# A change to a kernel

A Trainium2 kernel in raw Bass. Each change is traced through the code before it is run; then its result is given, and at the end why.

## The inputs

From the reference program:

~~~python
kernel_name = 'mk_metaformer_d1_conv_nchw2048_r4_ada68d'
_drawn_inputs = setup_inputs
def setup_inputs(seed: int=0):
    np.random.seed(seed)
    _w = jnp.asarray
    def _rec_inputs():
        import jax
        import jax.numpy as jnp
        _gk = jax.random.key(seed)
        x = -7.109e-05 + 0.9999 * jax.random.normal(jax.random.fold_in(_gk, 1), (8, 512, 16, 16), jnp.float32)
        return x
    x = _rec_inputs()
    def _L0_conv_setup():
        import jax, jax.numpy as jnp
        import numpy as np
        BN_EPS = 1e-05
        key = jax.random.key(seed)
        k1, k2 = jax.random.split(key)
        B, C, H, W = (8, 512, 16, 16)
        x = jax.random.normal(k1, (B, C, H, W), dtype=jnp.float32)
        cfc_w = jax.random.normal(k2, (C, 3), dtype=jnp.float32) * 0.1
        bn_w = jnp.ones((C,), dtype=jnp.float32)
        bn_b = jnp.zeros((C,), dtype=jnp.float32)
        return {'x': x, 'cfc_w': cfc_w, 'bn_w': bn_w, 'bn_b': bn_b}
    _L0_conv_all = _L0_conv_setup()
    _L0_conv_in = {k: v for k, v in _L0_conv_all.items() if k in ('cfc_w', 'bn_w', 'bn_b')}
    del _L0_conv_all
    def _L0_ffn_setup():
        import jax, jax.numpy as jnp
        import numpy as np
        def _glu(x, wg, wu, wd):
            return jax.nn.silu(x @ wg) * (x @ wu) @ wd
        key = jax.random.key(seed)
        ks = jax.random.split(key, 8)
        B, S, H, I, E = (4, 512, 512, 512, 8)
        s = 0.02
        return {'hidden_states': jax.random.normal(ks[0], (B, S, H), jnp.float32), 'router_w': jax.random.normal(ks[1], (E, H), jnp.float32) * s, 'w1': jax.random.normal(ks[2], (E, H, I), jnp.float32) * s, 'v1': jax.random.normal(ks[3], (E, H, I), jnp.float32) * s, 'w2': jax.random.normal(ks[4], (E, I, H), jnp.float32) * s, 'shared_gate': jax.random.normal(ks[5], (I, H), jnp.float32) * s, 'shared_up': jax.random.normal(ks[6], (I, H), jnp.float32) * s, 'shared_down': jax.random.normal(ks[7], (H, I), jnp.float32) * s}
    _L0_ffn_all = _L0_ffn_setup()
    _L0_ffn_in = {k: v for k, v in _L0_ffn_all.items() if k in ('router_w', 'w1', 'v1', 'w2', 'shared_gate', 'shared_up', 'shared_down')}
    del _L0_ffn_all
    return {'x': x, 'L0_conv_cfc_w': _L0_conv_in['cfc_w'], 'L0_conv_bn_w': _L0_conv_in['bn_w'], 'L0_conv_bn_b': _L0_conv_in['bn_b'], 'L0_ffn_router_w': _L0_ffn_in['router_w'], 'L0_ffn_w1': _L0_ffn_in['w1'], 'L0_ffn_v1': _L0_ffn_in['v1'], 'L0_ffn_w2': _L0_ffn_in['w2'], 'L0_ffn_shared_gate': _L0_ffn_in['shared_gate'], 'L0_ffn_shared_up': _L0_ffn_in['shared_up'], 'L0_ffn_shared_down': _L0_ffn_in['shared_down']}
def setup_inputs(seed=0):
    import zlib
    import numpy as np
    out = dict(_drawn_inputs(seed))
    spreads = {'L0_conv_bn_w': (1.0, 0.6), 'L0_conv_bn_b': (0.0, 0.522)}
    factors = {'L0_ffn_router_w': 2.829, 'L0_ffn_w1': 2.685}
    for name, (base, spread) in spreads.items():
        noise = np.random.default_rng([zlib.crc32(name.encode()), seed]).standard_normal(out[name].shape)
        drawn = base * np.exp(spread * noise) if base else spread * noise
        out[name] = jnp.asarray(drawn.astype(out[name].dtype))
    for name, factor in factors.items():
        out[name] = (out[name] * factor).astype(out[name].dtype)
    return out
~~~

## The kernel

This version passes the check below. Parts that the changes do not touch are left out, as marked.

~~~python
from contextlib import ExitStack
import concourse.bass as bass
from concourse import mybir
F32 = mybir.dt.float32
F32R = mybir.dt.float32r
BF16 = mybir.dt.bfloat16
I32 = mybir.dt.int32
U32 = mybir.dt.uint32
ALU = mybir.AluOpType
ACT = mybir.ActivationFunctionType
AX_X = mybir.AxisListType.X
ds = bass.ds
P = 128
LN_C_EPS = 1e-6
# ... lines 15 to 17 left out
MEAN, STD, MAX = range(3)
GATE, UP, DOWN = range(3)
HI, LO = range(2)
# ... lines 21 to 27 stand in the diff
FLAG_COL, COLS = 12, 16
def program(nc, x_tok, conv_par, router, weights, xn_d, z_d, out):
    T, C = x_tok.shape
    B = 8
    TPB = T // B
    NT = T // P
    KC = C // P
    E = router.shape[1] // KC
    NSETS = weights.shape[0]
    NB = -(-(NT + E - 1) // RING) * RING
# ... lines 38 to 41 left out
    with ExitStack() as ctx:
        def sb(name, shape, dt=F32):
            return ctx.enter_context(nc.sbuf_tensor(name, shape, dt))
        def ps(name, shape, dt=F32):
            return ctx.enter_context(nc.psum_tensor(name, shape, dt))
        def sem(name):
            return ctx.enter_context(nc.semaphore(name))
        x_sb = sb("x_sb", [P, NT, C])
# ... lines 50 to 52 left out
        aring = sb("aring", [P, RING, C])
# ... lines 54 to 56 left out
        scratch = sb("scratch", [P, 2176])
        xg = aring
        zg = x_sb[:, 0:RING, :]
        ident = sb("ident", [P, P])
# ... lines 61 to 64 left out
        iota_f = sb("iota_f", [P, P])
# ... lines 66 to 71 left out
        par = sb("par", [P, KC * 5])
        rt = sb("rt", [P, KC, E])
        rhl = sb("rhl", [P, KC, 2, E], F32R)
# ... lines 75 to 80 stand in the diff
        U = sb("U", [P, B, KC, 3])
        U2 = aring[:, 3, 0:B * KC * 3].rearrange("p (b s) -> p b s", b=B)
        steps = sb("steps", [P, 2, SEARCH_STEPS])
        med = sb("med", [P, 16])
        medd = sb("medd", [P, B])
        zt = sb("zt", [P, B, KC])
# ... lines 87 to 93 left out
        eps_t = sb("eps_t", [P, 1])
        rtmp = diag[:, :, :].rearrange("p a c -> p (a c)")
        GU = ps("GU", [P, 4, C])
        th = ps("th", [P, C])
        tx = ps("tx", [P, C])
        yb = ps("yb", [P, C])
        ms = ps("ms", [P, C])
        x_in = [sem(f"x_in{b}") for b in range(B)]
        par_in = sem("par_in")
        rt_in = sem("rt_in")
# ... lines 104 to 106 left out
        t_norm = sem("t_norm")
        t_gated = sem("t_gated")
        t_x1 = sem("t_x1")
        t_bn = sem("t_bn")
# ... lines 111 to 115 left out
        consts = sem("consts")
        dv = sem("dv")
        pl = sem("pl")
        stats_a = sem("stats_a")
        rstd_a = sem("rstd_a")
        a_ready = sem("a_ready")
# ... lines 122 to 127 stand in the diff
        n_below = sem("n_below")
        medd_ready = sem("medd_ready")
        med_b = sem("med_b")
        z_ready = sem("z_ready")
        g_ready = sem("g_ready")
        diag_ready = sem("diag_ready")
        gate_bc = sem("gate_bc")
        gate_used = sem("gate_used")
        stats_b = sem("stats_b")
        rstd_b = sem("rstd_b")
        xn_ready = sem("xn_ready")
        xn_out = [sem(f"xn_out{u}") for u in range(RING)]
        tx_done = sem("tx_done")
        xhi = sem("xhi")
        xlo = sem("xlo")
        rhl_ready = sem("rhl_ready")
        logits = sem("logits")
        logits_used = sem("logits_used")
# ... lines 146 to 158 left out
        sel_ready = sem("sel_ready")
# ... lines 160 to 162 left out
        x1_kept = sem("x1_kept")
        xg_in = [sem(f"xg_in{u}") for u in range(RING)]
        zg_in = [sem(f"zg_in{u}") for u in range(RING)]
        o_out = [sem(f"o_out{u}") for u in range(RING)]
# ... lines 167 to 172 stand in the diff
            return wbuf[:, ds(q, 1), k, part, kc, :].rearrange("p a c -> p (a c)")
        def tile_of(buf, t):
            if isinstance(t, int):
                return buf[:, t, :]
            return buf[:, ds(t, 1), :].rearrange("p a c -> p (a c)")
        def table_entries(eng, c, cols):
# ... lines 179 to 181 left out
            _, got = nc.values_load_multi_w_load_instructions(row.rearrange("p b c -> p (b c)"), engines=[eng.engine])
# ... lines 183 to 233 left out
        def _(pool):
            n_own = [0]
            def own(ins):
                n_own[0] += 1
                ins.then_inc(pl, 1)
                pool.wait_ge(pl, n_own[0])
            bk = lambda row: cpow[:, row, :].rearrange("p (b k) -> p b k", b=B)
            pool.iota(iota_i[:, :], pattern=[[1, P]], base=0, channel_multiplier=0).then_inc(iotas, 1)
            pool.iota(pidx_i[:, :], pattern=[[0, 2]], base=0, channel_multiplier=1).then_inc(iotas, 1)
            pool.memset(cpow[:, 0, :], -0.5).then_inc(consts, 1)
            pool.memset(cpow[:, 1, :], 0.5).then_inc(consts, 1)
# ... lines 245 to 250 stand in the diff
            pool.memset(ident[:, :], 0.0).then_inc(pl, 1)
            pool.memset(sel8[:, :], 0.0).then_inc(pl, 1)
            pool.memset(bdiag[:, :, :], 1.0).then_inc(pl, 1)
            n_own[0] = 3
            own(pool.memset(upper[:, :], 1.0))
            pool.affine_select(out=ident[:, :], in_=ident[:, :], compare_op=ALU.not_equal, fill=1.0, base=0,
                               pattern=[[-1, P]], channel_multiplier=1).then_inc(consts, 1)
            pool.affine_select(out=sel8[:, :], in_=sel8[:, :], compare_op=ALU.not_equal, fill=1.0, base=0,
                               pattern=[[-TPART, B]], channel_multiplier=1).then_inc(consts, 1)
            pool.affine_select(out=upper[:, :], in_=upper[:, :], compare_op=ALU.is_gt, fill=0.0, base=0,
                               pattern=[[1, P]], channel_multiplier=-1).then_inc(consts, 1)
            own(pool.affine_select(out=bdiag[:, :, :], in_=bdiag[:, :, :], compare_op=ALU.is_ge, fill=0.0, base=0,
                                   pattern=[[-TPART, B], [0, TPART]], channel_multiplier=1))
# ... lines 264 to 286 stand in the diff
                                   ident[:, :].unsqueeze(1).to_broadcast([P, KC, P]),
                                   src.unsqueeze(2).to_broadcast([P, KC, P]), ALU.mult).then_inc(diag_ready, 1)
            def rstd_tile(t, u):
                pool.wait_ge(stats_b, t + 1)
                r = rsb[:, u:u + 1]
                pool.tensor_tensor(r, mvb[:, u, 1:2], eps_t[:, 0:1], ALU.add).then_inc(t_eps, 1)
                pool.wait_ge(t_eps, t + 1)
                pool.tensor_tensor(r, r, cpow[:, 0, 0:1], ALU.pow).then_inc(rstd_b, 1)
# ... lines 295 to 360 left out
                with pool.If(table_entries(pool, b, range(LAST_COL, LAST_COL + 1))[0] > 0):
                    stored(b)
        @block.scalar
# ... lines 364 to 373 stand in the diff
            def silu_gate(n, parity):
                act.wait_ge(g_done, n + 1)
                act.activation(sg[:, parity, :], gu(parity, GATE), ACT.Silu).then_inc(silu, 1)
# ... lines 377 to 401 stand in the diff
                    with act.If(due[k] > 0):
                        other, first, loaded = table_entries(act, c, range(OTHER_COL, LOADED_COL + 1))
                        act.wait_ge(w_in[k], loaded)
                        act.wait_ge(y_done if k == DOWN else u_done, first + NT)
# ... lines 406 to 411 left out
            def last(b, u, j, base):
# ... lines 413 to 417 left out
        def _(dve):
            n_own = [0]
            def own(ins):
                n_own[0] += 1
                ins.then_inc(dv, 1)
                dve.wait_ge(dv, n_own[0])
# ... lines 424 to 428 left out
            dve.tensor_scalar(i128[:, :], iota_f[:, 0:NT], float(P), None, ALU.mult).then_inc(dv, 1)
            dve.tensor_scalar(rev8[:, :], iota_f[:, 0:E], -1.0, float(E), ALU.mult, ALU.add).then_inc(dv, 1)
            n_own[0] += 2
            width = SEARCH_TO - SEARCH_FROM
            for i in range(SEARCH_STEPS):
                step = width / (TPART + 1) ** (i + 1)
                dve.memset(steps[:, 0, i:i + 1], step).then_inc(dv, 1)
# ... lines 436 to 444 stand in the diff
                    dve.bn_stats(bnst[:, h, :], x_sb[:, 2 * b + h, :]).then_inc(dv, 1)
                    n_own[0] += 1
                dve.wait_ge(dv, n_own[0])
                for h in range(2):
                    ins = dve.bn_aggr(mva[:, 2 * b + h, :], bnst[:, h, :])
                    if h == 0:
                        n_own[0] += 1
                        ins.then_inc(dv, 1)
# ... lines 453 to 491 stand in the diff
            dve.wait_ge(v_ready, 1)
            low, cnt, ind, thr, v1, c1, m2, cand = (med[:, i:i + 1] for i in range(8))
            junk = aring[:, 0:3, :].rearrange("p a c -> p (a c)")
# ... lines 495 to 519 left out
            own(dve.tensor_tensor(U2[:, :, :], Uf, cw, ALU.mult))
            own(dve.tensor_reduce(zt[:, :, :], U2[:, :, :].rearrange("p b (k s) -> p b k s", s=3), AX_X, ALU.add))
            bnw = par[:, 3 * KC:4 * KC].unsqueeze(1).to_broadcast([P, B, KC])
# ... lines 523 to 551 stand in the diff
                                  xT[:, slot, HI, :, :].bitcast(F32), ALU.subtract).then_inc(xlo, 1)
            def keep_logits(t, u):
                dve.wait_ge(logits, t + 1)
                dve.tensor_copy(lraw[:, t, :] if isinstance(t, int) else tile_of(lraw, t), th[:, 0:2 * E]).then_inc(logits_used, 1)
            def h_lo(n, parity):
                dve.wait_ge(hhi, n + 1)
                dve.tensor_tensor(hT[:, parity, LO, :, :], th[:, :].rearrange("p (k t) -> p k t", k=KC),
                                  hT[:, parity, HI, :, :].bitcast(F32), ALU.subtract).then_inc(hlo, 1)
            def gated(n, parity):
                dve.wait_ge(silu, n + 1)
                dve.wait_ge(u_done, n + 1)
                dve.tensor_tensor(sg[:, parity, :], sg[:, parity, :], gu(parity, UP), ALU.mult).then_inc(hid, 1)
            def add_shared(t):
# ... lines 565 to 584 stand in the diff
                    add_shared(n)
                    keep_logits(t, u)
# ... lines 587 to 596 left out
            rank = te(rtmp[:, 352:480])
            nblk, end, first = (rtmp[:, 480 + i * E:480 + (i + 1) * E] for i in range(3))
            first128 = rtmp[:, 504:512]
            cmp = rtmp[:, 512:640].rearrange("p (e t) -> p e t", e=E)
            slot = rtmp[:, 640:656]
            slot_i = rtmp[:, 656:688].bitcast(I32).rearrange("p (a t) -> p a t", a=2)
            slot_bj = rtmp[:, 688:720].rearrange("p (a t) -> p a t", a=2)
            nfield = 6
# ... lines 605 to 610 left out
            def choose():
                dve.wait_ge(logits_used, NT)
                own(dve.tensor_tensor(L, lraw[:, :, 0:E], lraw[:, :, E:2 * E], ALU.add))
                own(dve.tensor_reduce(mx, L, AX_X, ALU.max))
                dve.tensor_scalar(w_rt[:, :], mx, -1.0, None, ALU.mult).then_inc(w_ready, 1)
                own(dve.tensor_tensor(score, L, mx.unsqueeze(2).to_broadcast(inT), ALU.is_equal))
                rev = rev8[:, :].unsqueeze(1).to_broadcast(inT)
                own(dve.tensor_tensor(score, score, rev, ALU.mult))
                own(dve.tensor_reduce(best, score, AX_X, ALU.max))
                dve.tensor_tensor(onehot, best.unsqueeze(2).to_broadcast(inT), rev, ALU.is_equal).then_inc(onehot_ready, 1)
            def place():
# ... lines 622 to 635 left out
                own(dve.tensor_copy(slot_bj, slot_i))
                dve.tensor_tensor(inblk, iota_f[:, :].unsqueeze(1).to_broadcast([P, NT, P]),
# ... lines 638 to 643 stand in the diff
                own(dve.memset(field[:, :, 2], 1.0))
                own(dve.tensor_copy(field[:, :, 3], w_rt[:, :]))
                own(dve.tensor_tensor(wrest, w_rt[:, :], field[:, :, 3], ALU.subtract))
# ... lines 647 to 649 left out
                for f in range(nfield):
                    dve.tensor_tensor(sel[:, :, f, :], blk, field[:, :, f].unsqueeze(2).to_broadcast([P, NT, NB]),
                                      ALU.mult).then_inc(sel_ready, 1)
            def slot_tables():
                dve.wait_ge(slots_done, 1)
                S = ms[:, 136:136 + nfield * NB].rearrange("p (f b) -> p f b", f=nfield)
                tok, row, wgt = (slotinfo[:, i, :] for i in range(3))
                own(dve.tensor_copy(tok, S[:, 0, :]))
                own(dve.tensor_tensor(tok, tok, S[:, 1, :], ALU.add))
                dve.tensor_copy(tokidx[:, :], tok).then_inc(slots_ready, 1)
                own(dve.tensor_scalar(row, S[:, 2, :], -2.0 * T, 2.0 * T, ALU.mult, ALU.add))
                own(dve.tensor_tensor(row, row, tok, ALU.add))
                dve.tensor_copy(scatidx[:, :], row).then_inc(slots_ready, 1)
# ... lines 663 to 689 stand in the diff
                own(dve.tensor_copy(odd, ei))
                own(dve.tensor_scalar(ft[:, :, SLOT_COL], odd, -1.0, 1.0, ALU.mult, ALU.add))
                own(dve.tensor_copy(ft[:, :, OTHER_COL], odd))
# ... lines 693 to 698 left out
                own(dve.tensor_scalar(live, e_b, float(E - 1), None, ALU.is_lt))
                own(dve.tensor_scalar(nblk_b, nblk_b, 1.0, None, ALU.subtract))
                for k in range(3):
# ... lines 702 to 708 stand in the diff
                dve.tensor_copy(tab[0:1, 0:NB, OTHER_COL:FLAG_COL + 3], ft[:, :, OTHER_COL:FLAG_COL + 3]).then_inc(tables, 1)
            def next_set(c, due, ks):
                for k in ks:
                    with dve.If(due[k] > 0):
                        other, first, loaded, before = table_entries(dve, c, range(OTHER_COL, BEFORE_COL + 1))
                        dve.wait_ge(whi, before + (k + 4))
                        dve.wait_ge(wlo, before + (k + 3))
                        lo, hi = (wbuf[:, ds(other, 1), k, part, :, :].rearrange("p a k c -> p (a k) c") for part in (LO, HI))
                        dve.tensor_tensor(lo, wraw[:, k, :, :], hi.bitcast(F32), ALU.subtract).then_inc(wlo, 1)
            def add_routed(n, b, u, count):
                dve.wait_ge(y_done, n + 1)
# ... lines 720 to 740 stand in the diff
                x_lo(b + (NT + 2), u % 2)
                due = table_entries(dve, b + 1, range(FLAG_COL, FLAG_COL + 3))
# ... lines 743 to 745 left out
            def last(b, u, j, base):
# ... lines 747 to 750 left out
            groups(dve, step, last)
        @block.tensor
        def _(pe):
# ... lines 754 to 770 stand in the diff
            last.then_inc(v_ready, 1)
            for i in range(SEARCH_STEPS):
                pe.wait_ge(below, i + 1)
                pe.matmul(yb[:, 0:1], bdiag[:, :, :].rearrange("p b r -> p (b r)"), med[:, 2:3], start=True, stop=True).then_inc(n_below, 1)
            pe.wait_ge(medd_ready, 1)
            pe.matmul(yb[:, 8:8 + B], ones[:, :], medd[:, :], start=True, stop=True).then_inc(med_b, 1)
            def spread_gate(b, u):
                pe.wait_ge(diag_ready, b + 1)
                if not (isinstance(b, int) and b == 0):
                    pe.wait_ge(gate_used, 2 * b if isinstance(b, int) else b * 2)
                pe.matmul(ms[:, :], ones[:, :], diag[:, u, :], start=True, stop=True).then_inc(gate_bc, 1)
            def transpose_x(n, src):
                if not (isinstance(n, int) and n == 0):
                    pe.wait_ge(xlo, n)
                for k in range(KC):
                    last = pe.transpose(tx[:, k * P:(k + 1) * P], src[:, k * P:(k + 1) * P], ident[:, :])
                last.then_inc(tx_done, 1)
            def transpose_h(n, parity):
                pe.wait_ge(hid, n + 1)
                if not (isinstance(n, int) and n == 0):
                    pe.wait_ge(hlo, n)
                for k in range(KC):
                    last = pe.transpose(th[:, k * P:(k + 1) * P], sg[:, parity, k * P:(k + 1) * P], ident[:, :])
                last.then_inc(th_done, 1)
# ... lines 795 to 801 left out
            def gate_product(n, slot, parity, q, before):
                pe.wait_ge(wlo, before + 1)
                pe.wait_ge(xlo, n + 1)
                product(gu(parity, GATE), xT[:, slot], q, GATE).then_inc(g_done, 1)
            def up_product(n, slot, parity, q, before):
                pe.wait_ge(wlo, before + 2)
                product(gu(parity, UP), xT[:, slot], q, UP).then_inc(u_done, 1)
            def down_product(n, parity, q, before):
                pe.wait_ge(wlo, before + 3)
                pe.wait_ge(hlo, n + 1)
                if not (isinstance(n, int) and n == 0):
                    pe.wait_ge(y_used, n)
                product(yb[:, :], hT[:, parity], q, DOWN).then_inc(y_done, 1)
            def route(t, slot):
                pe.wait_ge(xlo, t + 1)
                if not (isinstance(t, int) and t == 0):
                    pe.wait_ge(logits_used, t)
                for kc in range(KC):
                    for lp in (HI, LO):
                        last = pe.matmul(th[:, 0:2 * E], xT[:, slot, lp, kc, :], rhl[:, kc, :, :].rearrange("p h e -> p (h e)"),
# ... lines 822 to 838 stand in the diff
                    gate_product(n + 1, (u + 1) % RING, (u + 1) % 2, 0, 0)
                    pe.wait_ge(logits_used, n + RING)
                    transpose_h(n, u % 2)
                    up_product(n + 1, (u + 1) % RING, (u + 1) % 2, 0, 0)
                    pe.wait_ge(xn_ready, n + RING + 1)
# ... lines 844 to 848 left out
            def rank():
                pe.wait_ge(onehot_ready, 1)
                oh = rtmp[:, 288:352].bitcast(BF16)
                pe.matmul(ms[:, 0:128], upper[:, :], oh, start=True, stop=False)
                for i in range(NT - 1):
                    pe.matmul(ms[:, (i + 1) * E:NT * E].rearrange("p (t e) -> p t e", e=E), ones_bf[:, :],
                              oh[:, i * E:(i + 1) * E].unsqueeze(1).to_broadcast([P, NT - 1 - i, E]),
                              start=False, stop=(i == NT - 2))
                for i in range(NT):
                    last = pe.matmul(ms[:, 128:136], ones_bf[:, :], oh[:, i * E:(i + 1) * E], start=(i == 0), stop=(i == NT - 1))
                last.then_inc(rank_done, 1)
            def fill_slots():
                nf = 6
                inblk = scratch[:, 0:NT * P // 2].bitcast(BF16).rearrange("p (t s) -> p t s", s=P)
                sel = scratch[:, 1024:1024 + NT * nf * NB // 2].bitcast(BF16).rearrange("p (t n) -> p t n", t=NT)
                pe.wait_ge(sel_ready, 1 + nf)
# ... lines 865 to 885 stand in the diff
                q, ready, q_after, ready_after = table_entries(pe, b, range(SLOT_COL, READY2_COL + 1))
                gate_product(n + 1, 1 - u % 2, 1 - u % 2, q_after, ready_after)
                transpose_h(n, u % 2)
                up_product(n + 1, 1 - u % 2, 1 - u % 2, q_after, ready_after)
                pe.wait_ge(xg_in[ahead], j * 16 + 16 * (base + 1 + (u + 2) // RING))
                transpose_x(n + 2, xg[:, ahead, :])
                down_product(n, u % 2, q, ready)
            def last(b, u, j, base):
# ... lines 894 to 904 left out
    batch, chans, height, width = x.shape
# ... lines 906 to 926 left out
~~~

## The check

Each version is built for the chip and then run in the instruction-level simulator with its race detector on. The run must end, and the outputs must be finite and agree with the reference within bounds. A version can fail by a data race, a semaphore race, a deadlock, NaN or inf, wrong values, a read of memory that it has not written, or a refusal by the build. The simulator fills memory that was never written with NaN and refuses most reads of bytes that still belong to an earlier tile. The race detector takes semaphore waits and drains, with what follows from them, as order. Queue order serves between TensorE's matmuls and transposes, except in the row-tile case below; on another engine it does not order a compute instruction's write after an earlier compute instruction's read, whatever the distance. It also counts as data races, when nothing orders them, two engines on one PSUM bank and 32-partition quadrant, reads included; two matmuls from different row tiles of one tiling mode into one bank and quadrant; and two Pool instructions in which different Q7 cores both read or both write the same 16 partitions, the cores being counted from each operand's start partition. A wait on an engine's compute instruction covers its earlier compute instructions. Most reads of SBUF or PSUM bytes last written under another tensor's name are refused, padding included.

## Change 1, to the kernel above

~~~diff
--- before.py
+++ after.py
@@ -21,7 +21,7 @@
 RING = 4
 SEARCH_FROM, SEARCH_TO = -24.0, 24.0
 SEARCH_STEPS = 7
-N_CONSTS = 12
+N_CONSTS = 13
 SLOT_COL, READY_COL, SLOT2_COL, READY2_COL = range(4)
 MORE_COL, LAST_COL = 4, 5
 OTHER_COL, FIRST_COL, LOADED_COL, BEFORE_COL = range(8, 12)
@@ -75,6 +75,10 @@
         bnst = sb("bnst", [P, 4, 6])
         mva = sb("mva", [P, NT, 2])
         rsa = sb("rsa", [P, NT])
+        nma = sb("nma", [P, NT])
+        nmean = sb("nmean", [P, B, KC])
+        minus_share = sb("minus_share", [P, 1])
+        warm = sb("warm", [P, 2])
         mvb = sb("mvb", [P, RING, 2])
         rsb = sb("rsb", [P, RING])
         cpow = sb("cpow", [P, 4, B * KC])
@@ -122,6 +126,10 @@
         aT_ready = sem("aT_ready")
         chan_done = sem("chan_done")
         std_done = sem("std_done")
+        ch_mean = sem("ch_mean")
+        ch_mean_kept = sem("ch_mean_kept")
+        sq_done = sem("sq_done")
+        warmed = sem("warmed")
         ub_ready = sem("ub_ready")
         v_ready = sem("v_ready")
         below = sem("below")
@@ -167,6 +175,8 @@
         block = ctx.enter_context(nc.Block())
         def gu(parity, which):
             return GU[:, 2 * parity + which, :]
+        def mean_bank(b):
+            return (ms, yb)[b % 2]
         def wset(q, k, part, kc):
             if isinstance(q, int):
                 return wbuf[:, q, k, part, kc, :]
@@ -245,6 +255,7 @@
             pool.memset(cpow[:, 2, :], -1.0).then_inc(consts, 1)
             pool.memset(cpow[:, 3, :], 2.718281828459045).then_inc(consts, 1)
             pool.memset(eps_t[:, :], LN_T_EPS).then_inc(consts, 1)
+            pool.memset(minus_share[:, :], -1.0 / TPB).then_inc(consts, 1)
             pool.memset(ones[:, :], 1.0).then_inc(consts, 1)
             pool.memset(ones_bf[:, :], 1.0).then_inc(consts, 1)
             pool.memset(g[:, B, :], 0.0).then_inc(consts, 1)
@@ -264,23 +275,30 @@
             pool.affine_select(out=bdiag[:, :, :], in_=bdiag[:, :, :], compare_op=ALU.is_ge, fill=0.0,
                                base=TPART - 1, pattern=[[TPART, B], [0, TPART]], channel_multiplier=-1).then_inc(consts, 1)
             pool.wait_ge(consts, N_CONSTS)
+            def token_rstd(b):
+                pool.wait_ge(stats_a, b + 1)
+                r, m = rsa[:, 2 * b:2 * b + 2], nma[:, 2 * b:2 * b + 2]
+                pool.tensor_scalar(m, mva[:, 2 * b:2 * b + 2, 0], -1.0, None, ALU.mult).then_inc(pl, 1)
+                n_own[0] += 1
+                own(pool.tensor_scalar(r, mva[:, 2 * b:2 * b + 2, 1], LN_C_EPS, None, ALU.add))
+                own(pool.tensor_tensor(r, r, cpow[:, 0, 0:2], ALU.pow))
+                pool.tensor_tensor(m, m, r, ALU.mult).then_inc(rstd_a, 1)
+            def channel_std(b):
+                pool.wait_ge(sq_done, KC * (b + 1))
+                own(pool.tensor_scalar(zt[:, b, :], zt[:, b, :], 1.0 / (TPB - 1), None, ALU.mult))
+                pool.tensor_tensor(U[:, b, :, STD], zt[:, b, :], cpow[:, 1, 0:KC], ALU.pow).then_inc(std_done, 1)
             for b in range(B):
-                pool.wait_ge(stats_a, b + 1)
-                own(pool.tensor_scalar(rsa[:, 2 * b:2 * b + 2], mva[:, 2 * b:2 * b + 2, 1], LN_C_EPS, None, ALU.add))
-                pool.tensor_tensor(rsa[:, 2 * b:2 * b + 2], rsa[:, 2 * b:2 * b + 2], cpow[:, 0, 0:2],
-                                   ALU.pow).then_inc(rstd_a, 1)
-            pool.wait_ge(chan_done, B)
-            own(pool.tensor_scalar(zt[:, :, :], U[:, :, :, STD], float(TPB) / (TPB - 1), None, ALU.mult))
-            pool.tensor_tensor(U[:, :, :, STD], zt[:, :, :], bk(1), ALU.pow).then_inc(std_done, 1)
+                token_rstd(b)
+                if b >= 2:
+                    channel_std(b - 2)
+            channel_std(B - 2)
+            channel_std(B - 1)
             def split_lo(q, k, raw, hi, lo):
                 pool.wait_ge(whi, 3 * q + k + 1)
                 pool.tensor_tensor(lo, raw, hi.bitcast(F32), ALU.subtract).then_inc(wlo, 1)
             for k in range(3):
                 split_lo(0, k, wraw[:, k, :, :], wbuf[:, 0, k, HI, :, :], wbuf[:, 0, k, LO, :, :])
-            pool.wait_ge(z_ready, 1)
-            own(pool.tensor_tensor(g[:, 0:B, :], bk(3), zt[:, :, :], ALU.pow))
-            own(pool.tensor_scalar(g[:, 0:B, :], g[:, 0:B, :], 1.0, None, ALU.add))
-            own(pool.tensor_tensor(g[:, 0:B, :], g[:, 0:B, :], bk(2), ALU.pow))
+            pool.wait_ge(g_ready, 1)
             def spread_diag(b, u):
                 src = g[:, b, :] if isinstance(b, int) else g[:, ds(b, 1), :].rearrange("p a k -> p (a k)")
                 pool.tensor_tensor(diag[:, u, :].rearrange("p (k c) -> p k c", k=KC),
@@ -364,10 +382,48 @@
         def _(act):
             def split_hi(raw, hi):
                 act.activation(hi, raw, ACT.Copy).then_inc(whi, 1)
+            act.wait_ge(consts, N_CONSTS)
+            act.activation(warm[:, 0:1], eps_t[:, 0:1], ACT.Sigmoid).then_inc(warmed, 1)
+            def token_norm(b):
+                act.wait_ge(rstd_a, b + 1)
+                if b >= 2:
+                    act.wait_ge(aT_ready, b - 1)
+                for t in (2 * b, 2 * b + 1):
+                    act.activation(aring[:, t % RING, :], x_sb[:, t, :], ACT.Identity, bias=nma[:, t:t + 1],
+                                   scale=rsa[:, t:t + 1]).then_inc(a_ready, 1)
+            def channel_squares(b):
+                aT = GU[:, 2 * (b % 2):2 * (b % 2) + 2, :].rearrange("p a (h t) -> p (a h) t", t=TPB)
+                junk = scratch[:, P:P + 2 * KC * TPB].rearrange("p (a k t) -> p a k t", a=2, k=KC)
+                act.wait_ge(aT_ready, b + 1)
+                act.activation(nmean[:, b, :], mean_bank(b)[:, 0:KC], ACT.Copy).then_inc(ch_mean_kept, 1)
+                act.wait_ge(ch_mean_kept, b + 1)
+                if b >= 2:
+                    act.wait_ge(sq_done, KC * (b - 1))
+                for k in (2, 3, 0, 1):
+                    if k == 0:
+                        act.wait_ge(chan_done, 2 * b + 1)
+                    act.activation(junk[:, b % 2, k, :], aT[:, k, :], ACT.Square, bias=nmean[:, b, k:k + 1],
+                                   accum_out=zt[:, b, k:k + 1]).then_inc(sq_done, 1)
+            token_norm(0)
+            token_norm(1)
+            for b in range(B):
+                channel_squares(b)
+                if b + 2 < B:
+                    token_norm(b + 2)
             for q in range(2):
                 for k in range(3):
                     act.wait_ge(w_in[k], 16 * (q + 1))
                     split_hi(wraw[:, k, :, :], wbuf[:, q, k, HI, :, :])
+            act.wait_ge(z_ready, 1)
+            act.activation(g[:, 0:B, :], zt[:, :, :], ACT.Sigmoid, scale=-1.0).then_inc(g_ready, 1)
+            act.activation(warm[:, 1:2], eps_t[:, 0:1], ACT.Silu).then_inc(warmed, 1)
+            def norm_a(t, u):
+                act.wait_ge(z_ready, 1)
+                if not isinstance(t, int):
+                    act.wait_ge(xn_out[u], (t - u) * 4)
+                    act.wait_ge(tx_done, t - 3)
+                bias, scale = (v[:, t:t + 1] if isinstance(t, int) else v[:, ds(t, 1)] for v in (nma, rsa))
+                act.activation(aring[:, u, :], tile_of(x_sb, t), ACT.Identity, bias=bias, scale=scale).then_inc(t_norm, 1)
             def x_hi(n, slot):
                 act.wait_ge(tx_done, n + 1)
                 act.activation(xT[:, slot, HI, :, :], tx[:, :].rearrange("p (k t) -> p k t", k=KC), ACT.Copy).then_inc(xhi, 1)
@@ -377,25 +433,29 @@
             def h_hi(n, parity):
                 act.wait_ge(th_done, n + 1)
                 act.activation(hT[:, parity, HI, :, :], th[:, :].rearrange("p (k t) -> p k t", k=KC), ACT.Copy).then_inc(hhi, 1)
-            def keep_x1(t, u):
-                act.wait_ge(t_x1, t + 1)
-                act.activation(tile_of(x_sb, t), aring[:, u, :], ACT.Copy).then_inc(x1_kept, 1)
-            for t in range(RING):
-                keep_x1(t, t)
-                x_hi(t, t)
+            norm_a(0, 0)
+            norm_a(1, 1)
+            norm_a(2, 2)
+            norm_a(3, 3)
+            x_hi(0, 0)
+            x_hi(1, 1)
+            x_hi(2, 2)
             silu_gate(0, 0)
+            x_hi(3, 3)
             with act.Fori(0, NT // RING - 1) as j:
                 for u in range(RING):
                     n = j * RING + u
-                    keep_x1(n + RING, u)
+                    norm_a(n + RING, u)
                     h_hi(n, u % 2)
                     silu_gate(n + 1, (u + 1) % 2)
                     x_hi(n + RING, u)
-            for n in range(NT - RING, NT):
+            for n in range(NT - RING, NT - 1):
                 h_hi(n, n % 2)
                 silu_gate(n + 1, (n + 1) % 2)
-                if n >= NT - 2:
-                    x_hi(n + 2, n % 2)
+            h_hi(NT - 1, 1)
+            x_hi(NT, 0)
+            silu_gate(NT, 0)
+            x_hi(NT + 1, 1)
             def next_set(c):
                 due = table_entries(act, c, range(FLAG_COL, FLAG_COL + 3))
                 for k in range(3):
@@ -436,9 +496,6 @@
                 dve.tensor_scalar(steps[:, 1, i:i + 1], pidx[:, 1:2], 1.0, step, ALU.add, ALU.mult).then_inc(dv, 1)
                 n_own[0] += 2
             own(dve.memset(med[:, 0:1], SEARCH_FROM))
-            dve.wait_ge(rt_in, 16)
-            own(dve.tensor_copy(rhl[:, :, HI, :], rt[:, :, :]))
-            dve.tensor_tensor(rhl[:, :, LO, :], rt[:, :, :], rhl[:, :, HI, :].bitcast(F32), ALU.subtract).then_inc(rhl_ready, 1)
             def token_stats(b):
                 dve.wait_ge(x_in[b], 16)
                 for h in range(2):
@@ -453,39 +510,27 @@
                 ins.then_inc(stats_a, 1)
                 dve.wait_ge(dv, n_own[0])
                 dve.wait_ge(stats_a, b + 1)
-            def token_norm(b):
-                dve.wait_ge(rstd_a, b + 1)
-                for h in range(2):
-                    if b >= 2:
-                        dve.wait_ge(aT_ready, b - 1)
-                    t = 2 * b + h
-                    dve.tensor_scalar(aring[:, t % RING, :], x_sb[:, t, :], mva[:, t, 0:1], rsa[:, t:t + 1],
-                                      ALU.subtract, ALU.mult).then_inc(a_ready, 1)
-            def channel_stats(b):
+            def channel_max(b, half):
                 dve.wait_ge(aT_ready, b + 1)
-                aT = GU[:, 2 * (b % 2):2 * (b % 2) + 2, :].rearrange("p a (h t) -> p (a h) t", t=TPB)
-                for k in range(KC):
-                    dve.bn_stats(bnst[:, k, :], aT[:, k, :]).then_inc(dv, 1)
-                    n_own[0] += 1
-                dve.wait_ge(dv, n_own[0])
-                dve.tensor_reduce(U[:, b, :, MAX], aT, AX_X, ALU.max).then_inc(dv, 1)
-                n_own[0] += 1
-                for k in range(KC):
-                    dve.bn_aggr(U[:, b, k, 0:2], bnst[:, k, :]).then_inc(dv, 1)
-                    n_own[0] += 1
-                dve.wait_ge(dv, n_own[0])
-                dve.engine_nop().then_inc(chan_done, 1)
+                if half:
+                    dve.wait_ge(sq_done, KC * b + 2)
+                aT = GU[:, 2 * (b % 2) + half, :].rearrange("p (h t) -> p h t", t=TPB)
+                dve.tensor_reduce(U[:, b, 2 * half:2 * half + 2, MAX], aT, AX_X, ALU.max).then_inc(chan_done, 1)
             token_stats(0)
             token_stats(1)
-            token_norm(0)
-            for b in range(1, B):
-                if b + 1 < B:
-                    token_stats(b + 1)
-                token_norm(b)
-                channel_stats(b - 1)
-            channel_stats(B - 1)
+            for b in range(B):
+                channel_max(b, 0)
+                if b + 2 < B:
+                    token_stats(b + 2)
+                channel_max(b, 1)
+            dve.wait_ge(rt_in, 16)
+            own(dve.tensor_copy(rhl[:, :, HI, :], rt[:, :, :]))
+            dve.tensor_tensor(rhl[:, :, LO, :], rt[:, :, :], rhl[:, :, HI, :].bitcast(F32), ALU.subtract).then_inc(rhl_ready, 1)
             ub = scratch[:, 0:NV].rearrange("p (s b r) -> p s b r", s=KC * 3, b=B)
-            dve.wait_ge(std_done, 1)
+            dve.wait_ge(ch_mean_kept, B)
+            own(dve.tensor_scalar(U[:, :, :, MEAN], nmean[:, :, :], -1.0, None, ALU.mult))
+            dve.wait_ge(chan_done, 2 * B)
+            dve.wait_ge(std_done, B)
             Uf = U[:, :, :, :].rearrange("p b k s -> p b (k s)")
             dve.tensor_copy(ub, Uf.rearrange("p b s -> p s b").unsqueeze(3).to_broadcast([P, KC * 3, B, TPART])).then_inc(ub_ready, 1)
             V = GU[:, 0:3, :].rearrange("p a c -> p (a c)")
@@ -523,29 +568,22 @@
             bnb = par[:, 4 * KC:5 * KC].unsqueeze(1).to_broadcast([P, B, KC])
             own(dve.scalar_tensor_tensor(out=zt[:, :, :], in0=zt[:, :, :], scalar=-1.0 / (1.0 + BN_EPS) ** 0.5, in1=bnw, op0=ALU.mult, op1=ALU.mult))
             dve.tensor_tensor(zt[:, :, :], zt[:, :, :], bnb, ALU.subtract).then_inc(z_ready, 1)
-            def gate_and_norm(t, u):
+            def gate_tile(t, u, batch):
                 buf, xt = aring[:, u, :], tile_of(x_sb, t)
-                mean_a, r_a = mva[:, ds(t, 1), 0], rsa[:, ds(t, 1)]
-                if not isinstance(t, int):
-                    dve.wait_ge(xn_out[u], (t - u) * 4)
-                    dve.wait_ge(tx_done, t - 3)
-                dve.tensor_scalar(buf, xt, mean_a, r_a, ALU.subtract, ALU.mult).then_inc(t_norm, 1)
                 dve.wait_ge(t_norm, t + 1)
-                dve.wait_ge(gate_bc, half(t, u) + 1)
+                dve.wait_ge(gate_bc, batch + 1)
                 dve.tensor_tensor(buf, buf, ms[:, :], ALU.mult).then_inc(gate_used, 1)
                 dve.wait_ge(gate_used, t + 1)
-                dve.tensor_tensor(buf, xt, buf, ALU.add).then_inc(t_x1, 1)
+                dve.tensor_tensor(xt, xt, buf, ALU.add).then_inc(t_x1, 1)
+                dve.wait_ge(z_ready, 1)
                 dve.wait_ge(t_x1, t + 1)
-                dve.bn_stats(bnst[:, 0, :], buf).then_inc(t_bn, 1)
+                dve.bn_stats(bnst[:, u, :], xt).then_inc(t_bn, 1)
                 dve.wait_ge(z_ready, 1)
                 dve.wait_ge(t_bn, t + 1)
-                dve.bn_aggr(mvb[:, u, :], bnst[:, 0, :]).then_inc(stats_b, 1)
-                dve.wait_ge(x1_kept, t + 1)
+                dve.bn_aggr(mvb[:, u, :], bnst[:, u, :]).then_inc(stats_b, 1)
+            def norm_tile(t, u):
                 dve.wait_ge(rstd_b, t + 1)
-                dve.tensor_scalar(buf, buf, mvb[:, u, 0:1], rsb[:, u:u + 1], ALU.subtract, ALU.mult).then_inc(xn_ready, 1)
-            def half(t, u):
-                return t // 2 if isinstance(t, int) else batch_of[u]
-            batch_of = [None] * RING
+                dve.tensor_scalar(aring[:, u, :], tile_of(x_sb, t), mvb[:, u, 0:1], rsb[:, u:u + 1], ALU.subtract, ALU.mult).then_inc(xn_ready, 1)
             def x_lo(n, slot):
                 dve.wait_ge(xhi, n + 1)
                 dve.tensor_tensor(xT[:, slot, LO, :, :], tx[:, :].rearrange("p (k t) -> p k t", k=KC),
@@ -565,20 +603,29 @@
                 dve.wait_ge(y_done, t + 1)
                 xt = tile_of(x_sb, t)
                 dve.tensor_tensor(xt, xt, yb[:, :], ALU.add).then_inc(y_used, 1)
-            for t in range(RING):
-                gate_and_norm(t, t)
-                if t:
-                    x_lo(t - 1, t - 1)
-                    keep_logits(t - 1, t - 1)
-            x_lo(RING - 1, RING - 1)
-            keep_logits(RING - 1, RING - 1)
+            gate_tile(0, 0, 0)
+            gate_tile(1, 1, 0)
+            norm_tile(0, 0)
+            gate_tile(2, 2, 1)
+            x_lo(0, 0)
+            norm_tile(1, 1)
+            gate_tile(3, 3, 1)
+            keep_logits(0, 0)
+            x_lo(1, 1)
+            norm_tile(2, 2)
+            norm_tile(3, 3)
+            keep_logits(1, 1)
+            x_lo(2, 2)
+            keep_logits(2, 2)
             gated(0, 0)
+            x_lo(3, 3)
+            keep_logits(3, 3)
             with dve.Fori(0, NT // RING - 1) as j:
                 for u in range(RING):
                     n = j * RING + u
                     t = n + RING
-                    batch_of[u] = j * 2 + (2 + u // 2)
-                    gate_and_norm(t, u)
+                    gate_tile(t, u, j * 2 + (2 + u // 2))
+                    norm_tile(t, u)
                     h_lo(n, u % 2)
                     gated(n + 1, (u + 1) % 2)
                     x_lo(t, u)
@@ -638,6 +685,7 @@
                                   slot_bj[:, 1, :].unsqueeze(2).to_broadcast([P, NT, P]), ALU.is_equal).then_inc(sel_ready, 1)
                 own(dve.tensor_tensor(blk, iota_f[:, 0:NB].unsqueeze(1).to_broadcast([P, NT, NB]),
                                       slot_bj[:, 0, :].unsqueeze(2).to_broadcast([P, NT, NB]), ALU.is_equal))
+            def fields():
                 dve.wait_ge(w_ready, 2)
                 own(dve.tensor_copy(field[:, :, 0], pidx[:, 0:1].to_broadcast([P, NT])))
                 own(dve.tensor_copy(field[:, :, 1], i128[:, :]))
@@ -663,27 +711,25 @@
                 own(dve.tensor_copy(wgt, S[:, 5, :]))
                 own(dve.tensor_tensor(wgt, wgt, S[:, 4, :], ALU.add))
                 dve.tensor_tensor(wgt, wgt, S[:, 3, :], ALU.add).then_inc(slots_ready, 1)
-            def block_table():
-                be = [1, NB, E]
-                o = [0]
-                def t1(n):
-                    o[0] += n
-                    return scratch[0:1, o[0] - n:o[0]]
-                c3 = t1(NB * E).rearrange("p (b e) -> p b e", e=E)
-                oh = t1(NB * E).rearrange("p (b e) -> p b e", e=E)
-                e_b, first_b, nblk_b, r_b, fl, odd, live, after = (t1(NB) for _ in range(8))
-                ft = t1(NB * COLS).rearrange("p (b c) -> p b c", c=COLS)
-                ei = t1(NB).bitcast(I32)
-                row1 = lambda v: v[0:1, :]
-                bidx = iota_f[0:1, 0:NB]
-                own(dve.tensor_tensor(c3, row1(end).unsqueeze(1).to_broadcast(be), bidx.unsqueeze(2).to_broadcast(be), ALU.is_le))
+            be = [1, NB, E]
+            c3, oh = (rtmp[0:1, i * NB * E:(i + 1) * NB * E].rearrange("p (b e) -> p b e", e=E) for i in range(2))
+            e_b, first_b, nblk_b, r_b, fl, odd, live, after = (rtmp[0:1, 512 + i * NB:512 + (i + 1) * NB] for i in range(8))
+            ei = rtmp[0:1, 512 + 8 * NB:512 + 9 * NB].bitcast(I32)
+            ft = scratch[0:1, 0:NB * COLS].rearrange("p (b c) -> p b c", c=COLS)
+            bidx = iota_f[0:1, 0:NB]
+            n_e, end_e, first_e = (v[0:1, :] for v in (nblk, end, first))
+            def block_experts():
+                dve.wait_ge(sel_ready, 1 + nfield)
+                own(dve.tensor_tensor(c3, end_e.unsqueeze(1).to_broadcast(be), bidx.unsqueeze(2).to_broadcast(be), ALU.is_le))
                 own(dve.tensor_reduce(e_b, c3, AX_X, ALU.add))
                 own(dve.tensor_scalar(e_b, e_b, float(E - 1), None, ALU.min))
                 own(dve.tensor_tensor(oh, iota_f[0:1, 0:E].unsqueeze(1).to_broadcast(be), e_b.unsqueeze(2).to_broadcast(be), ALU.is_equal))
-                own(dve.tensor_tensor(c3, oh, row1(first).unsqueeze(1).to_broadcast(be), ALU.mult))
+                own(dve.tensor_tensor(c3, oh, first_e.unsqueeze(1).to_broadcast(be), ALU.mult))
                 own(dve.tensor_reduce(first_b, c3, AX_X, ALU.add))
-                own(dve.tensor_tensor(c3, oh, row1(nblk).unsqueeze(1).to_broadcast(be), ALU.mult))
+                own(dve.tensor_tensor(c3, oh, n_e.unsqueeze(1).to_broadcast(be), ALU.mult))
                 own(dve.tensor_reduce(nblk_b, c3, AX_X, ALU.add))
+                own(dve.tensor_tensor(after, end_e[:, E - 1:E].to_broadcast([1, NB]), bidx, ALU.subtract))
+            def block_table():
                 own(dve.tensor_tensor(r_b, bidx, first_b, ALU.subtract))
                 own(dve.tensor_copy(ei, e_b))
                 own(dve.tensor_scalar(ei, ei, 1, None, ALU.bitwise_and))
@@ -702,7 +748,6 @@
                     own(dve.tensor_scalar(fl, nblk_b, float(k), None, ALU.min))
                     own(dve.tensor_tensor(fl, fl, r_b, ALU.is_equal))
                     own(dve.tensor_tensor(ft[:, :, FLAG_COL + k], fl, live, ALU.mult))
-                own(dve.tensor_tensor(after, row1(end)[:, E - 1:E].to_broadcast([1, NB]), bidx, ALU.subtract))
                 own(dve.tensor_scalar(ft[:, :, MORE_COL], after, 1.5, None, ALU.is_gt))
                 own(dve.tensor_scalar(ft[:, :, LAST_COL], after, 1.0, None, ALU.is_equal))
                 own(dve.tensor_copy(tab[0:1, 0:NB, 0:LAST_COL + 1], ft[:, :, 0:LAST_COL + 1]))
@@ -720,21 +765,27 @@
                 dve.wait_ge(zg_in[u], count)
                 dve.scalar_tensor_tensor(out=zg[:, u, :], in0=yb[:, :], scalar=slotinfo[:, 2, ds(b, 1)], in1=zg[:, u, :],
                                          op0=ALU.mult, op1=ALU.add).then_inc(y_used, 1)
-            for n in range(NT - RING, NT):
-                i = n - (NT - RING)
-                if i == 0:
-                    choose()
-                if i == 1:
-                    place()
-                if i == 2:
-                    slot_tables()
-                h_lo(n, n % 2)
-                gated(n + 1, (n + 1) % 2)
-                if n >= NT - 2:
-                    x_lo(n + 2, n % 2)
-                add_shared(n)
-                if i == 2:
-                    block_table()
+            n = NT - RING
+            choose()
+            h_lo(n, 0)
+            gated(n + 1, 1)
+            place()
+            add_shared(n)
+            h_lo(n + 1, 1)
+            gated(n + 2, 0)
+            fields()
+            block_experts()
+            add_shared(n + 1)
+            slot_tables()
+            h_lo(n + 2, 0)
+            gated(n + 3, 1)
+            add_shared(n + 2)
+            h_lo(n + 3, 1)
+            x_lo(n + 4, 0)
+            add_shared(n + 3)
+            block_table()
+            gated(n + 4, 0)
+            x_lo(n + 5, 1)
             def step(b, u, j, base):
                 h_lo(b + NT, u % 2)
                 gated(b + (NT + 1), 1 - u % 2)
@@ -754,17 +805,22 @@
             pe.wait_ge(consts, N_CONSTS)
             for b in range(B):
                 if b >= 2:
-                    pe.wait_ge(chan_done, b - 1)
+                    pe.wait_ge(chan_done, 2 * (b - 1))
+                    pe.wait_ge(sq_done, KC * (b - 1))
                 aT = GU[:, 2 * (b % 2):2 * (b % 2) + 2, :].rearrange("p a (h t) -> p (a h) t", t=TPB)
                 for h in range(2):
                     t = 2 * b + h
                     pe.wait_ge(a_ready, t + 1)
                     for k in range(KC):
-                        last = pe.transpose(aT[:, k, h * P:(h + 1) * P], aring[:, t % RING, k * P:(k + 1) * P], ident[:, :])
+                        pe.transpose(aT[:, k, h * P:(h + 1) * P], aring[:, t % RING, k * P:(k + 1) * P], ident[:, :])
+                for k in range(KC):
+                    for h in range(2):
+                        last = pe.matmul(mean_bank(b)[:, k:k + 1], aring[:, (2 * b + h) % RING, k * P:(k + 1) * P],
+                                         minus_share[:, :], start=(h == 0), stop=(h == 1))
                 last.then_inc(aT_ready, 1)
             ub = scratch[:, 0:NV].rearrange("p (s r) -> p s r", s=KC * 3)
             pe.wait_ge(ub_ready, 1)
-            pe.wait_ge(chan_done, B)
+            pe.wait_ge(chan_done, 2 * B)
             V = GU[:, 0:3, :].rearrange("p a c -> p (a c)")
             for s in range(KC * 3):
                 last = pe.transpose(V[:, s * P:(s + 1) * P], ub[:, s, :], ident[:, :])
@@ -822,17 +878,22 @@
                                          start=(kc == 0 and lp == HI), stop=(kc == KC - 1 and lp == LO))
                 last.then_inc(logits, 1)
             pe.wait_ge(rhl_ready, 1)
+            def prepare(t):
+                pe.wait_ge(xn_ready, t + 1)
+                transpose_x(t, aring[:, t, :])
             spread_gate(0, 0)
-            for t in range(RING):
-                pe.wait_ge(xn_ready, t + 1)
-                if t == 1:
-                    spread_gate(1, 1)
-                if t == 3:
-                    spread_gate(2, 0)
-                transpose_x(t, aring[:, t, :])
-                route(t, t)
+            prepare(0)
+            spread_gate(1, 1)
             gate_product(0, 0, 0, 0, 0)
+            prepare(1)
+            route(0, 0)
             up_product(0, 0, 0, 0, 0)
+            prepare(2)
+            route(1, 1)
+            spread_gate(2, 0)
+            prepare(3)
+            route(2, 2)
+            route(3, 3)
             with pe.Fori(0, NT // RING - 1) as j:
                 for u in range(RING):
                     n = j * RING + u
@@ -865,21 +926,30 @@
                 for i in range(NT):
                     last = pe.matmul(ms[:, 136:136 + nf * NB], inblk[:, i, :], sel[:, i, :], start=(i == 0), stop=(i == NT - 1))
                 last.then_inc(slots_done, 1)
-            for n in range(NT - RING, NT):
-                q, before = (0, 0) if n + 1 < NT else (1, 3)
-                slot = (n + 1) % RING if n + 1 < NT else 0
-                gate_product(n + 1, slot, (n + 1) % 2, q, before)
-                pe.wait_ge(logits_used, NT)
-                transpose_h(n, n % 2)
-                up_product(n + 1, slot, (n + 1) % 2, q, before)
-                if n == NT - RING:
-                    rank()
-                if n == NT - RING + 1:
-                    fill_slots()
-                if n >= NT - 2:
-                    pe.wait_ge(xg_in[n + 2 - NT], 16)
-                    transpose_x(n + 2, xg[:, n + 2 - NT, :])
-                down_product(n, n % 2, 0, 0)
+            n = NT - RING
+            gate_product(n + 1, 1, 1, 0, 0)
+            pe.wait_ge(logits_used, NT)
+            transpose_h(n, 0)
+            up_product(n + 1, 1, 1, 0, 0)
+            rank()
+            down_product(n, 0, 0, 0)
+            gate_product(n + 2, 2, 0, 0, 0)
+            transpose_h(n + 1, 1)
+            up_product(n + 2, 2, 0, 0, 0)
+            down_product(n + 1, 1, 0, 0)
+            gate_product(n + 3, 3, 1, 0, 0)
+            fill_slots()
+            transpose_h(n + 2, 0)
+            up_product(n + 3, 3, 1, 0, 0)
+            down_product(n + 2, 0, 0, 0)
+            transpose_h(n + 3, 1)
+            pe.wait_ge(xg_in[0], 16)
+            transpose_x(n + 4, xg[:, 0, :])
+            down_product(n + 3, 1, 0, 0)
+            gate_product(n + 4, 0, 0, 1, 3)
+            up_product(n + 4, 0, 0, 1, 3)
+            pe.wait_ge(xg_in[1], 16)
+            transpose_x(n + 5, xg[:, 1, :])
             def step(b, u, j, base):
                 n = b + NT
                 ahead = (u + 2) % RING
~~~

### Trace

**Step 1. The hunks, in order.**
- `N_CONSTS` goes from 12 to 13. New SBUF tensors are `nma`, `nmean`, `minus_share` and `warm`. New semaphores are `ch_mean`, `ch_mean_kept`, `sq_done` and `warmed`. `mean_bank` alternates banks `ms` and `yb`.
- Pool: a `minus_share` memset, `token_rstd` (also fills `nma`), and a per-batch `channel_std`. It now waits on `g_ready`.
- ACT: takes `token_norm`, new `channel_squares`, the sigmoid into `g`, and `norm_a`. `keep_x1` goes and the tail is unrolled.
- DVE: `channel_max`, later `rhl`, `gate_tile`/`norm_tile`, and a new prologue order. `fields` is split off `place`, and `block_experts` moves temporaries into `rtmp`; `ft` starts at `scratch` 0; new tail.
- PE: mean matmuls, new waits on `chan_done`/`sq_done`, new prologue and tail order.

**Step 2. Constants.** One `.then_inc(consts, 1)` is added with the memset, so 13 agrees. PE and ACT wait for 13 before `minus_share` or `eps_t` is read.

**Step 3. Statistics, first trips.** Sizes are B=8, TPB=256, NT=16, KC=4. Pool computes m=-mean and r=(var+eps)^-0.5, then m*r. The first `m` write increments `pl` with `n_own` raised, and the following `own` waits cover it. ACT computes r*x - mean*r after `rstd_a` reaches b+1, which is the same normalization.
Batch 0 fills slots 0 and 1, batch 1 slots 2 and 3. Batch 2 waits `aT_ready >= 1`, which the last mean matmul of batch 0 raises, after all reads of slots 0 and 1. For b=7 the wait is 6, covering batch 5. The ring is safe.

**Step 4. Mean matmuls.** Each k does `start=(h == 0)`, then `stop=(h == 1)`, before the next k starts. Does the next start lose column k? The Trainium skill's PSUM page says `first_mm` clears bits over the bank, not data, and group k is already closed. The value survives. The product is tokens times -1/256, shape [128,1]: minus the mean. ACT copies it, waits `ch_mean_kept`, and uses it as the bias.
Bank reuse at batch b waits `sq_done >= 4*(b-1)`; batch 2 waits for 4, all squares of batch 0, issued after that copy. Batch 7 waits for 24, batch 5's last. Ordered.

**Step 5. Do ACT and DVE meet in one GU bank?** k=0,1 lie in the pair's first bank, k=2,3 in the second. ACT squares 2 and 3 while DVE takes half 0. ACT then waits `chan_done >= 2*b+1`; DVE half 1 waits `sq_done >= 4*b+2`. For b=0 these are 1 and 2, for b=7 15 and 30. They swap banks without overlap. PE refills the pair only after `chan_done >= 2*(b-1)` and `sq_done >= 4*(b-1)`.

**Step 6. Junk and the std.** The ACT junk ends at 128+2048=2176, the exact width of `scratch`. Its half is reused at b after `sq_done >= 4*(b-1)`. `ub` overwrites it after `std_done >= 8`, which follows `sq_done` 32. Pool divides the squares by 255 and raises to 0.5, the same std as before. `accum_out` writes each `zt` column and Pool reads it after four increments.

**Step 7. Can this phase deadlock?** ACT norms batches 0 and 1, then squares 0, needing `chan_done` 1. DVE gives that after `aT_ready` 1, then does stats 2. Pool does rstd 2 before std 0, so norm 2 follows. At b=3 Pool first needs `sq_done` 4, already possible. The last batches need no stats. Progress holds.

**Step 8. The gate.** `zt` is minus the batch-normed logit, and `Sigmoid` with scale -1 gives 1/(1+e^zt), as before. `g_ready` orders Pool after it. No printed line raises `g_ready` elsewhere; the remaining Pool lines are left out.

**Step 9. Tile norm.** `norm_a` overwrites `aring`, which held `junk` and `U2`: `z_ready` comes after both are done. For t=4 it waits `xn_out[0] >= 16` and `tx_done >= 1`; for t=15, 48 and 12. DVE adds into `x_sb` only after `t_norm`, so ACT's read is finished.
`mvb[:, u]` is rewritten at t while `norm_tile(t-4)` read it. DVE's queue is no order here, but `t_norm` t+1 follows `tx_done` t-3, which follows `xn_ready` t-3. The read is complete. `bnst[:, u]` is covered by the earlier `rstd_b` wait.
`x1_kept` is no longer raised. Its visible waiter went too; the DMA queue's lines are left out.

**Step 10. Prologue.** PE: spread 0, prepare 0, spread 1 (`gate_used` 2), gate 0, prepare 1, route 0, up 0, prepare 2, route 1, spread 2 (`gate_used` 4), prepare 3, route 2, route 3. DVE does gates 0 and 1 before norm 0. Gate 2 needs `gate_bc` 2, then x_lo 0 frees gate 0. Keep 0 needs only prepare 1 and route 0; norm 2 frees prepare 2; x_lo 2 frees prepare 3. ACT's silu 0 sits after x_hi 2 and before x_hi 3, and its `g_done` 1 is early. No cycle. Each transpose into `tx` waits for the prior `xlo`.

**Step 11. Routing temporaries.** NB=24, so `c3` and `oh` take `rtmp` 0:384, clear of `nblk/end/first` at 480:504. Do they hit the one-hot at 288:352, which PE reads? `block_experts` waits `sel_ready >= 7`, and those products follow the rank read. The row vectors and `ei` fill 512:728, over `slot_bj` at 688:720, whose last reads are covered by that wait and an `own`. `ft` overwrites PE's `inblk` only in `block_table`, after `slot_tables` waited `slots_done`. That bounds PE's reads.

**Step 12. Tail.** PE: gate 13, transpose 12, up 13, rank, down 12; gate 14, transpose 13, up 14, down 13; gate 15, fill, transpose 14, up 15, down 14; transpose 15, tx 16, down 15, gate 16, up 16, tx 17. DVE's `place` needs rank, and PE reaches it after up 13, which `gated` 13 needs. `fields` precedes `slot_tables`, so fill can run. `x_lo(16)` needs tx 16, before down 15; `gated(16)` comes after both products. ACT has h_hi 15, x_hi 16, silu 16, x_hi 17, the same order. Slots xT 0 and 1 were last read for tiles 12 and 13, both finished. The group loop starts from the old state: products 16 and tx 17 done.

**Step 13. Space.** The additions are about 204 bytes per partition. Several allocations are left out, so the total cannot be formed; the large buffers do appear to fill most of SBUF.

**Step 14. Weighing.** No printed line leads to a race, a cycle or a wrong value. The riskiest new access is DVE and ACT sharing `GU`, closed by `act.wait_ge(chan_done, 2 * b + 1)` and `dve.wait_ge(sq_done, KC * b + 2)`. The remainder is unseen lines and space. The forecast is a pass.

Verdict before the run: it passes the check (chance of passing: 82 in 100).

### Result

The version passed the check.

## Why change 1 passed

A near version failed with a data race:

~~~text
PsumBankConflict: PSUM bank conflict (core 0): Activation READ(ms) and the earlier PE WRITE(ms) both use PSUM bank 7, partitions 0-31, and nothing orders them: the earlier instruction is PE instruction #29 and engine Activation is only synchronized with PE instructions through #16.
Prior Instruction I-6692 :  PE Matmult out=[dt.float32@ms_set+6:[[512, 128], [1, 1]]] in=[dt.float32@minus_share_set:[[1, 128], [1, 1]], dt.float32@aring_set+1280:[[2048, 128], [1, 128]]] start_tensor_calc=True stop_tensor_calc=False tile_size=(128, 128) tile_position=(0, 0) 
[cut]
~~~

From that version to this one (the hunks that bear on the fault; 2 others are left out):

~~~diff
--- before.py
+++ after.py
@@ -176,4 +176,6 @@
         def gu(parity, which):
             return GU[:, 2 * parity + which, :]
+        def mean_bank(b):
+            return (ms, yb)[b % 2]
         def wset(q, k, part, kc):
             if isinstance(q, int):
@@ -394,9 +396,11 @@
                 junk = scratch[:, P:P + 2 * KC * TPB].rearrange("p (a k t) -> p a k t", a=2, k=KC)
                 act.wait_ge(aT_ready, b + 1)
-                act.activation(nmean[:, b, :], ms[:, b * KC:(b + 1) * KC], ACT.Copy).then_inc(ch_mean_kept, 1)
+                act.activation(nmean[:, b, :], mean_bank(b)[:, 0:KC], ACT.Copy).then_inc(ch_mean_kept, 1)
                 act.wait_ge(ch_mean_kept, b + 1)
                 if b >= 2:
                     act.wait_ge(sq_done, KC * (b - 1))
-                for k in range(KC):
+                for k in (2, 3, 0, 1):
+                    if k == 0:
+                        act.wait_ge(chan_done, 2 * b + 1)
                     act.activation(junk[:, b % 2, k, :], aT[:, k, :], ACT.Square, bias=nmean[:, b, k:k + 1],
                                    accum_out=zt[:, b, k:k + 1]).then_inc(sq_done, 1)
@@ -507,14 +511,17 @@
                 dve.wait_ge(dv, n_own[0])
                 dve.wait_ge(stats_a, b + 1)
-            def channel_max(b):
+            def channel_max(b, half):
                 dve.wait_ge(aT_ready, b + 1)
-                aT = GU[:, 2 * (b % 2):2 * (b % 2) + 2, :].rearrange("p a (h t) -> p (a h) t", t=TPB)
-                dve.tensor_reduce(U[:, b, :, MAX], aT, AX_X, ALU.max).then_inc(chan_done, 1)
+                if half:
+                    dve.wait_ge(sq_done, KC * b + 2)
+                aT = GU[:, 2 * (b % 2) + half, :].rearrange("p (h t) -> p h t", t=TPB)
+                dve.tensor_reduce(U[:, b, 2 * half:2 * half + 2, MAX], aT, AX_X, ALU.max).then_inc(chan_done, 1)
             token_stats(0)
             token_stats(1)
             for b in range(B):
+                channel_max(b, 0)
                 if b + 2 < B:
                     token_stats(b + 2)
-                channel_max(b)
+                channel_max(b, 1)
             dve.wait_ge(rt_in, 16)
             own(dve.tensor_copy(rhl[:, :, HI, :], rt[:, :, :]))
@@ -809,10 +816,10 @@
                 for k in range(KC):
                     for h in range(2):
-                        last = pe.matmul(ms[:, b * KC + k:b * KC + k + 1], aring[:, (2 * b + h) % RING, k * P:(k + 1) * P],
+                        last = pe.matmul(mean_bank(b)[:, k:k + 1], aring[:, (2 * b + h) % RING, k * P:(k + 1) * P],
                                          minus_share[:, :], start=(h == 0), stop=(h == 1))
                 last.then_inc(aT_ready, 1)
             ub = scratch[:, 0:NV].rearrange("p (s r) -> p s r", s=KC * 3)
             pe.wait_ge(ub_ready, 1)
-            pe.wait_ge(chan_done, B)
+            pe.wait_ge(chan_done, 2 * B)
             V = GU[:, 0:3, :].rearrange("p a c -> p (a c)")
             for s in range(KC * 3):
~~~

The easiest break is the bank holding the batch means. ACT copies batch b's means after `act.wait_ge(aT_ready, b + 1)`, while PE may already be working on batch b+1. `return (ms, yb)[b % 2]` sends those next products to the other bank. PE returns to a bank two batches later, after `pe.wait_ge(sq_done, KC * (b - 1))`. For batch 2 that is 4, reached by squares that follow ACT's copy of batch 0.

The near version kept every mean in `ms` at separate columns. Each batch has 8 transposes and 8 matmuls, so PE #16 ends batch 0. PE #29 is the first product for column 6, which is b=1, k=2. ACT was synchronized only through #16, so its read of `ms` is batch 0's copy: batch 1's copy would follow `aT_ready` 2. Distinct columns do not help: the check and the Trainium skill's PSUM page both count a conflict by bank and 32-partition quadrant.

The same edit separates ACT and DVE in `GU`. ACT squares k=2,3 while DVE takes half 0; then `act.wait_ge(chan_done, 2 * b + 1)` and `dve.wait_ge(sq_done, KC * b + 2)` order the swap. The near version had no such exchange, but its printed message names only the `ms` pair.

On a chip. No chip run of this version is shown, and a pass in the simulator leaves that open.

The trace in hindsight. The forecast was right. Steps 4 and 5 decided it. Step 5 closed the `GU` sharing with the two waits. Step 4 checked reuse of one mean bank two batches apart, but did not ask about ACT's copy of batch 0 beside PE's batch 1 products, the spot where the near version failed; step 1 only noted that `mean_bank` alternates. Step 7 misplaces one wait: Pool first needs `sq_done` 4 in `channel_std(0)`, which runs in trip b=2, after `token_rstd(2)` and before `token_rstd(3)`, not in trip b=3; its conclusion stands. Step 11's "those products follow the rank read" rests on left-out lines of `place`. Step 13's view that the large buffers fill most of SBUF is a guess; its 204 bytes recount as 64+128+4+8. The pass settles the doubts over space, the removed `x1_kept` increments and the single use of `g_ready` for this build and simulator run.

To carry over. When per-batch matmul results move into a PSUM bank that another engine evacuates, check the evacuation of batch b against the writes of batch b+1 by bank and quadrant, not by column, as well as the reuse two batches later.
